# Use the idle x_in buffer for residual tiles 4 and 5 in the final drain frame

A Trainium2 kernel in raw Bass, reviewed for correctness before it was run.

## The reference

~~~python
import numpy as np
import jax
import jax.numpy as jnp
def _softmax(x, axis=-1):
    return jax.nn.softmax(x, axis=axis)
def _gelu(x):
    return jax.nn.gelu(x, approximate=True)
def _silu(x):
    return jax.nn.silu(x)
def _sigmoid(x):
    return jax.nn.sigmoid(x)
def _layernorm(x, axis=-1, eps=1e-05):
    m = jnp.mean(x, axis=axis, keepdims=True)
    v = jnp.var(x, axis=axis, keepdims=True)
    return (x - m) / jnp.sqrt(v + eps)
def _scatter_add(tgt, idx, src, axis=0):
    return tgt.at[idx].add(src)
def _segment_sum(src, seg, n):
    return jax.ops.segment_sum(src, seg, n)
kernel_name = 'mk_adj_resnorm_d2_adj_r2_97401a'
def setup_inputs(seed: int=0):
    np.random.seed(seed)
    _w = jnp.asarray
    def _rec_inputs():
        import jax
        import jax.numpy as jnp
        _gk = jax.random.key(seed)
        x = -0.0001538 + 1 * jax.random.normal(jax.random.fold_in(_gk, 1), (8, 1024, 384), jnp.float32)
        _a = jax.random.bernoulli(jax.random.fold_in(_gk, 2), 0.00390625, (8, 1024, 1024))
        _a = jnp.logical_or(_a, jnp.swapaxes(_a, -1, -2))
        _a = jnp.logical_or(_a, jnp.eye(1024, dtype=bool))
        _af = _a.astype(jnp.float32)
        _af = _af * jax.random.uniform(jax.random.fold_in(_gk, 3), (8, 1024, 1024), jnp.float32, 0.05, 4.42607)
        adj = _af
        return (x, adj)
    x, adj = _rec_inputs()
    def _L0_gnn_setup():
        import jax, jax.numpy as jnp
        import numpy as np
        NUM_HEADS = 12
        HIDDEN = 384
        HEAD = HIDDEN // NUM_HEADS
        B, N = (16, 256)
        key = jax.random.key(seed)
        ks = jax.random.split(key, 9)
        s = 0.02
        return {'x': jax.random.normal(ks[0], (B, N, HIDDEN), jnp.float32), 'spatial_encoding': jax.random.normal(ks[1], (B, N, N), jnp.float32), 'edge_encoding': jax.random.normal(ks[2], (B, N, N), jnp.float32), 'Wq': jax.random.normal(ks[3], (HIDDEN, HIDDEN), jnp.float32) * s, 'Wk': jax.random.normal(ks[4], (HIDDEN, HIDDEN), jnp.float32) * s, 'Wv': jax.random.normal(ks[5], (HIDDEN, HIDDEN), jnp.float32) * s, 'bv': jax.random.normal(ks[6], (HIDDEN,), jnp.float32) * s, 'Wo': jax.random.normal(ks[7], (HIDDEN, HIDDEN), jnp.float32) * s, 'bo': jax.random.normal(ks[8], (HIDDEN,), jnp.float32) * s}
    _L0_gnn_all = _L0_gnn_setup()
    _L0_gnn_in = {k: v for k, v in _L0_gnn_all.items() if k in ('Wq', 'Wk', 'Wv', 'bv', 'Wo', 'bo')}
    del _L0_gnn_all
    def _L1_gnn_setup():
        import jax, jax.numpy as jnp
        import numpy as np
        NUM_HEADS = 12
        HIDDEN = 384
        HEAD = HIDDEN // NUM_HEADS
        SCALE = HIDDEN ** (-0.5)
        key = jax.random.key(seed)
        ks = jax.random.split(key, 8)
        B, N = (16, 256)
        std = HIDDEN ** (-0.5)
        return {'x': jax.random.normal(ks[0], (B, N, HIDDEN), dtype=jnp.float32), 'encoding_bias': jax.random.normal(ks[1], (B, N, N), dtype=jnp.float32), 'Wq': jax.random.normal(ks[2], (HIDDEN, HIDDEN), dtype=jnp.float32) * std, 'Wk': jax.random.normal(ks[3], (HIDDEN, HIDDEN), dtype=jnp.float32) * std, 'Wv': jax.random.normal(ks[4], (HIDDEN, HIDDEN), dtype=jnp.float32) * std, 'bv': jax.random.normal(ks[5], (HIDDEN,), dtype=jnp.float32) * 0.01, 'Wo': jax.random.normal(ks[6], (HIDDEN, HIDDEN), dtype=jnp.float32) * std, 'bo': jax.random.normal(ks[7], (HIDDEN,), dtype=jnp.float32) * 0.01}
    _L1_gnn_all = _L1_gnn_setup()
    _L1_gnn_in = {k: v for k, v in _L1_gnn_all.items() if k in ('Wq', 'Wk', 'Wv', 'bv', 'Wo', 'bo')}
    del _L1_gnn_all
    return {'x': x, 'adj': adj, 'L0_gnn_Wq': _L0_gnn_in['Wq'], 'L0_gnn_Wk': _L0_gnn_in['Wk'], 'L0_gnn_Wv': _L0_gnn_in['Wv'], 'L0_gnn_bv': _L0_gnn_in['bv'], 'L0_gnn_Wo': _L0_gnn_in['Wo'], 'L0_gnn_bo': _L0_gnn_in['bo'], 'L1_gnn_Wq': _L1_gnn_in['Wq'], 'L1_gnn_Wk': _L1_gnn_in['Wk'], 'L1_gnn_Wv': _L1_gnn_in['Wv'], 'L1_gnn_bv': _L1_gnn_in['bv'], 'L1_gnn_Wo': _L1_gnn_in['Wo'], 'L1_gnn_bo': _L1_gnn_in['bo']}
def reference(x, adj, L0_gnn_Wq, L0_gnn_Wk, L0_gnn_Wv, L0_gnn_bv, L0_gnn_Wo, L0_gnn_bo, L1_gnn_Wq, L1_gnn_Wk, L1_gnn_Wv, L1_gnn_bv, L1_gnn_Wo, L1_gnn_bo):
    import jax
    import jax.numpy as jnp
    def _L0_gnn_ref(x, spatial_encoding, edge_encoding, Wq, Wk, Wv, bv, Wo, bo):
        import jax, jax.numpy as jnp
        import numpy as np
        NUM_HEADS = 12
        HIDDEN = 384
        HEAD = HIDDEN // NUM_HEADS
        B, N = (16, 256)
        b, n, h = x.shape
        scale = jnp.asarray(HIDDEN, x.dtype) ** (-0.5)
        q = (x @ Wq.T).reshape(b, n, NUM_HEADS, HEAD)
        k = (x @ Wk.T).reshape(b, n, NUM_HEADS, HEAD)
        v = (x @ Wv.T + bv).reshape(b, n, NUM_HEADS, HEAD)
        bias = (spatial_encoding + edge_encoding)[:, None]
        scores = jnp.einsum('bqhd,bkhd->bhqk', q, k) * scale + bias
        row_nonzero = jnp.any(scores != 0, axis=-1, keepdims=True)
        scores = jnp.where(row_nonzero, scores, -jnp.inf)
        p = jax.nn.softmax(scores, axis=-1)
        p = jnp.nan_to_num(p)
        out = jnp.einsum('bhqk,bkhd->bqhd', p, v).reshape(b, n, h)
        return out @ Wo.T + bo
    def _L1_gnn_ref(x, encoding_bias, Wq, Wk, Wv, bv, Wo, bo):
        import jax, jax.numpy as jnp
        import numpy as np
        NUM_HEADS = 12
        HIDDEN = 384
        HEAD = HIDDEN // NUM_HEADS
        SCALE = HIDDEN ** (-0.5)
        B, N, _ = x.shape
        q = (x @ Wq.T).reshape(B, N, NUM_HEADS, HEAD)
        k = (x @ Wk.T).reshape(B, N, NUM_HEADS, HEAD)
        v = (x @ Wv.T + bv).reshape(B, N, NUM_HEADS, HEAD)
        a = jnp.einsum('bnhd,bmhd->bhnm', q, k) * SCALE + encoding_bias[:, None, :, :]
        pad_mask = jnp.all(a == 0, axis=-1)
        a = jnp.where(pad_mask[..., None], -jnp.inf, a)
        a = jax.nn.softmax(a, axis=-1)
        a = jnp.nan_to_num(a)
        o = jnp.einsum('bhnm,bmhd->bnhd', a, v).reshape(B, N, HIDDEN)
        return o @ Wo.T + bo
    x = _layernorm(x + _L0_gnn_ref(x, adj, adj, L0_gnn_Wq, L0_gnn_Wk, L0_gnn_Wv, L0_gnn_bv, L0_gnn_Wo, L0_gnn_bo), axis=-1)
    x = _layernorm(x + _L1_gnn_ref(x, adj, L1_gnn_Wq, L1_gnn_Wk, L1_gnn_Wv, L1_gnn_bv, L1_gnn_Wo, L1_gnn_bo), axis=-1)
    return x
_drawn_inputs = setup_inputs
def setup_inputs(seed=0):
    import zlib
    import numpy as np
    out = dict(_drawn_inputs(seed))
    spreads = {}
    factors = {'L0_gnn_Wq': 8.0,
     'L0_gnn_Wk': 8.0,
     'L0_gnn_bv': 4.729,
     'L1_gnn_bv': 5.127,
     'L1_gnn_bo': 5.658}
    for name, (base, spread) in spreads.items():
        noise = np.random.default_rng([zlib.crc32(name.encode()), seed]).standard_normal(out[name].shape)
        drawn = base * np.exp(spread * noise) if base else spread * noise
        out[name] = jnp.asarray(drawn.astype(out[name].dtype))
    for name, factor in factors.items():
        out[name] = (out[name] * factor).astype(out[name].dtype)
    return out
~~~

## The kernel before

This version passed the check below.

~~~python
from contextlib import ExitStack
import concourse.bass as bass
from concourse import mybir
P = 128
LAYERS, BATCH, TOKENS, HIDDEN, HEADS = 2, 8, 1024, 384, 12
HEAD = HIDDEN // HEADS
STEPS = LAYERS * BATCH
KT = HIDDEN // P
TILES = TOKENS // P
GROUP = P // HEAD
GROUPS = HEADS // GROUP
HALF = TOKENS // 2
CHUNK = 2 * GROUP
CHUNKS = GROUPS * TILES // 2
CHUNKS_OF_GROUP = CHUNKS // GROUPS
ITEMS = CHUNKS * CHUNK
ITEMS_OF_GROUP = ITEMS // GROUPS
PAIR_Q = 2 * P
RING = 3
EPS = 1e-5
SCALE = float(HIDDEN) ** -0.5
F32 = mybir.dt.float32
F32R = mybir.dt.float32r
ACT = mybir.ActivationFunctionType
ALU = mybir.AluOpType
PT_RING = 12
PIECES = 4
PIECE = TILES // PIECES
SLOT_SUM = CHUNK + 3
SLOT_INVERSE = SLOT_SUM + PIECES - 1
SLOT_NORM = SLOT_INVERSE + 1
TIMETABLE = {("V", t): [(5 + t, 2)] * 3 for t in range(TILES)}
TIMETABLE |= {("X", t): [(slot - ITEMS, 1)] for t, slot in enumerate((45, 46, 50, 51, 58, 59, 62, 63))}
TIMETABLE |= {("O", t): at for t, at in enumerate((
    [(80, 2), (81, 1), (81, 1)], [(82, 2), (83, 1), (83, 2)], [(89, 2), (90, 1), (90, 2)],
    [(95, 1), (95, 2), (95, 2)], [(111, 2), (112, 1), (112, 2)], [(121, 1), (121, 2), (122, 1)],
    [(123, 1), (123, 2), (124, 1)], [(129, 2), (130, 1), (130, 2)]))}
TIMETABLE |= {("P", n): at for n, at in enumerate((
    [(64 - ITEMS, 2), (65 - ITEMS, 1), (66 - ITEMS, 1)], [(73 - ITEMS, 1), (74 - ITEMS, 1), (79 - ITEMS, 1)],
    [(71 - ITEMS, 1), (71 - ITEMS, 2), (72 - ITEMS, 1)], [(87 - ITEMS, 1), (87 - ITEMS, 2), (88 - ITEMS, 1)],
    [(0, 2), (1, 1), (2, 1)], [(17, 2), (18, 1), (19, 1)],
    [(23, 1), (23, 2), (24, 1)], [(31, 1), (31, 2), (32, 1)],
    [(39, 1), (39, 2), (40, 1)], [(47, 1), (48, 1), (49, 1)],
    [(41, 1), (41, 2), (42, 1)], [(55, 1), (56, 1), (57, 1)]))}
PROJECTED = sorted(range(4 * GROUPS), key=lambda n: TIMETABLE["P", n])
SLOT_STACK = [-28, -12, -16, 0, 3, 20, 25, 33, 41, 52, 48, 64]
HEAD_STACK = 2
SLOT_RES = [74, 76, 86, 88, 105, 113, 117, 127]
SLOT_BIAS = [77, 78, 88, 93, 108, 116, 120, 129]
SLOT_X = [38, 38, 47, 47, 52, 52, 60, 60]
SLOT_W_V, SLOT_W_QK = 59 - ITEMS, [43 - ITEMS, 91 - ITEMS, 14]
TAIL = 38
def turns_of_frame():
    turns = []
    for (kind, index), pieces in TIMETABLE.items():
        off = -(pieces[0][0] // ITEMS)
        assert pieces[-1][0] // ITEMS == -off
        turns.append(([(slot + ITEMS * off, window) for slot, window in pieces], kind, index, off))
    turns.sort()
    assert all(a[0][-1] <= b[0][0] for a, b in zip(turns, turns[1:]))
    return turns
TURNS = turns_of_frame()
assert all(pieces[-1][1] == 1 for pieces, kind, index, off in TURNS if kind == "P")
BEFORE = sum(1 for t in TURNS if t[3] == 1) - sum(1 for t in TURNS if t[3] == -1)
class Frame:
    def __init__(self, pair, odd, first=0, last=0):
        self.pair, self.odd = pair, odd
        self.f = 2 * pair + odd if isinstance(pair, int) else None
        f = self.f
        self.prev = f is None or f > 0
        self.cur = f is None or 0 <= f < STEPS
        self.next = f is None or f < STEPS - 1
        self.slots = ITEMS if f is None or f < STEPS else TAIL
    def count(self, per_step, n):
        return self.pair * (2 * per_step) + (self.odd * per_step + n)
    def has(self, off):
        return (self.prev, self.cur, self.next)[off + 1]
    def turn(self, kind, index, off=0):
        at = next(n for n, t in enumerate(TURNS) if t[1] == kind and t[2] == index)
        frame_off = off - TURNS[at][3]
        if self.f is None:
            return self.count(len(TURNS), frame_off * len(TURNS) + BEFORE + at + 1)
        return sum(1 for f in range(-1, self.f + frame_off + 1)
                   for t in (TURNS if f < self.f + frame_off else TURNS[:at + 1]) if 0 <= f + t[3] < STEPS)
    def projection(self, index, off):
        return self.count(4 * GROUPS, 4 * GROUPS * off + PROJECTED.index(index) + 1)
    def pieces_at(self, slot, window):
        found = []
        for pieces, kind, index, off in TURNS:
            here = [n for n, at in enumerate(pieces) if at == (slot, window)]
            if here and self.has(off):
                found.append((kind, index, off, here, len(pieces)))
        return found
    def turns_at(self, slot, window):
        return [(k, i, off) for k, i, off, here, n in self.pieces_at(slot, window) if n - 1 in here]
STACK_LAG = (ITEMS_OF_GROUP, ITEMS_OF_GROUP, ITEMS_OF_GROUP // 2, 0)
assert all(slot >= max(TIMETABLE["P", n][-1][0] + 1, ITEMS_OF_GROUP * (n // 4) - STACK_LAG[n % 4])
           for n, slot in enumerate(SLOT_STACK))
def wait(eng, sem, value):
    if not (isinstance(value, int) and value <= 0):
        eng.wait_ge(sem, value)
def settle(eng, fr, counter):
    if fr.f is None:
        eng.sem_inc(counter, 1)
def run_frames(eng, frame_program):
    frame_program(Frame(-1, 1))
    frame_program(Frame(0, 0))
    frame_program(Frame(0, 1))
    with eng.Fori(1, STEPS // 2 - 1) as pair:
        frame_program(Frame(pair, 0))
        frame_program(Frame(pair, 1))
    frame_program(Frame(STEPS // 2 - 1, 0))
    frame_program(Frame(STEPS // 2 - 1, 1))
    frame_program(Frame(STEPS // 2, 0))
def item_of(n):
    chunk = n // CHUNK
    return chunk // CHUNKS_OF_GROUP, (n % CHUNK) // 2, 2 * (chunk % CHUNKS_OF_GROUP) + n % 2
def before(n, lag):
    return (n - lag, 0) if n >= lag else (n - lag + ITEMS, -1)
def build(nc, x, adj, weights, biases, layer_consts, identity, out):
    ctx = ExitStack()
    with ctx:
        def sb(name, shape, dt=F32):
            return ctx.enter_context(nc.sbuf_tensor(name, shape, dt))
        def psum(name, shape):
            return ctx.enter_context(nc.psum_tensor(name, shape, F32))
        def sem(name):
            return ctx.enter_context(nc.semaphore(name))
        ident = sb("ident", [P, P])
        x_in = sb("x_in", [P, 2, HIDDEN])
        x_turned = sb("x_turned", [P, KT, TOKENS])
        w_even = sb("w_even", [P, 2, KT, P])
        w_odd = sb("w_odd", [P, KT * HIDDEN])
        w_v = w_odd[:].rearrange("p (k c) -> p k c", k=KT)
        w_qk = (w_even[:], w_even[:], w_odd[:, 0:2 * KT * P].rearrange("p (w k c) -> p w k c", w=2, k=KT))
        w_o = sb("w_o", [P, KT, HIDDEN])
        bias_v = sb("bias_v", [P, HIDDEN])
        bias_o = sb("bias_o", [P, HIDDEN])
        factors = sb("factors", [P, 5])
        consts = factors[:, 0:4].rearrange("p (b i) -> p b i", b=2)
        minus_half = factors[:, 4:5]
        part_hi = sb("part_hi", [P, 2, HALF], F32R)
        part_lo = sb("part_lo", [P, 2, HALF])
        k_stack = sb("k_stack", [P, 2, GROUP, TOKENS], F32R)
        q_stack = sb("q_stack", [P, 2, GROUP, HALF], F32R)
        adj_sb = sb("adj_sb", [P, TILES, TOKENS])
        probs = sb("probs", [P, RING, TOKENS])
        neg_max = sb("neg_max", [P, 2, CHUNK])
        row_sum = sb("row_sum", [P, 2, CHUNK])
        inverse = sb("inverse", [P, 2, CHUNK])
        guard = sb("guard", [P, 2, CHUNK])
        inverse_wide = sb("inverse_wide", [P, 2, GROUP, HEAD])
        inverse_turned = sb("inverse_turned", [P, PAIR_Q])
        probs_turned = sb("probs_turned", [P, PT_RING, TILES, P])
        values = sb("values", [P, TILES, HIDDEN])
        out_turned = sb("out_turned", [P, GROUPS, TOKENS])
        res = sb("res", [P, 2, HIDDEN])
        layer_stats = sb("layer_stats", [P, 2, 8])
        stats = layer_stats[:, :, 0:6]
        mean_var = layer_stats[:, :, 6:8]
        ps_scores = psum("ps_scores", [P, 2, TOKENS])
        ps_turn = psum("ps_turn", [P, 2, HALF])
        ps_out = psum("ps_out", [P, HALF])
        ps_shared = psum("ps_shared", [P, HALF])
        ident_loaded = sem("ident_loaded")
        x_loaded = [sem(f"x_loaded{i}") for i in range(2)]
        w_even_loaded, w_odd_loaded = sem("w_even_loaded"), sem("w_odd_loaded")
        wo_loaded = sem("wo_loaded")
        consts_loaded = sem("consts_loaded")
        stacked = [sem(f"stacked_{n}") for n in ("k0", "k1", "q0", "q1")]
        stacked_in_head = sem("stacked_in_head")
        adj_loaded = [sem(f"adj_loaded{j}") for j in range(TILES // 2)]
        res_loaded = [sem(f"res_loaded{i}") for i in range(2)]
        shared_filled = sem("shared_filled")
        shared_drained = sem("shared_drained")
        hi_ready = sem("hi_ready")
        lo_ready = sem("lo_ready")
        scores_ready = sem("scores_ready")
        shifted_ready = sem("shifted_ready")
        probs_ready = sem("probs_ready")
        turned_a = sem("turned_a")
        turned_b = sem("turned_b")
        moved_a = sem("moved_a")
        moved_b = sem("moved_b")
        pv_ready = sem("pv_ready")
        out_moved = sem("out_moved")
        inverse_filled = sem("inverse_filled")
        inverse_moved = sem("inverse_moved")
        inverse_ready = sem("inverse_ready")
        guard_step = sem("guard_step")
        wide_ready = sem("wide_ready")
        res_ready = sem("res_ready")
        stats_step = sem("stats_step")
        stats_ready = sem("stats_ready")
        eps_added = sem("eps_added")
        deviation_ready = sem("deviation_ready")
        normed = sem("normed")
        half_set = sem("half_set")
        out_stored = [sem(f"out_stored{i}") for i in range(2)]
        sp_settled, dve_settled, pool_settled = sem("sp_settled"), sem("dve_settled"), sem("pool_settled")
        block = ctx.enter_context(nc.Block())
        def stack_dmas(eng, eng_settled, stacked, fr, index, off):
            g, j = divmod(index, 4)
            buf = j // 2
            group = fr.count(GROUPS, GROUPS * off + g)
            wait(eng, lo_ready, fr.projection(index, off))
            settle(eng, fr, eng_settled)
            wait(eng, scores_ready, fr.count(ITEMS, ITEMS * off + ITEMS_OF_GROUP * g - STACK_LAG[j]))
            settle(eng, fr, eng_settled)
            for block_row in range(4):
                low = block_row % 2 if j >= 2 else block_row // 2
                part = part_lo[:] if low else part_hi[:].bitcast(F32)
                rows = slice(HEAD * block_row, HEAD * (block_row + 1))
                for h in range(GROUP):
                    src = part[HEAD * h:HEAD * (h + 1), buf, :]
                    if j < 2:
                        parity = (GROUPS * (fr.odd + off) + g) % 2
                        dst = k_stack[rows, parity, h, HALF * j:HALF * (j + 1)]
                    else:
                        dst = q_stack[rows, j - 2, h, :]
                    eng.dma_start(dst.bitcast(F32), src).then_inc(stacked[j], 16)
        def split_lo(eng, fr, index, off):
            buf = index % 4 // 2
            eng.wait_ge(hi_ready, fr.projection(index, off))
            eng.tensor_tensor(part_lo[:, buf, :], part_lo[:, buf, :], part_hi[:, buf, :].bitcast(F32),
                                    ALU.subtract).then_inc(lo_ready, 1)
        @block.sync
        def _(sp):
            def sp_wait(fr, sem, value):
                wait(sp, sem, value)
                settle(sp, fr, sp_settled)
            def frame(fr, layer, next_layer):
                def rows(tensor, off, in_layer, t0, n, cols):
                    b = fr.count(1, off - BATCH * in_layer)
                    view = tensor.rearrange("b (t p) c -> p b t c", p=P)
                    return view[:, bass.ds(b, 1), t0:t0 + n, :].rearrange("p b t c -> p (b t) c")
                def x_rows(off, in_layer, t):
                    return rows(out if in_layer else x, off, in_layer, t, 1, HIDDEN)
                def stored_before(off, in_layer):
                    if in_layer:
                        for s in out_stored:
                            sp_wait(fr, s, fr.count(64, 64 * (off - BATCH + 1)))
                for n in range(fr.slots):
                    if fr.cur and n == TAIL - 2:
                        if fr.prev:
                            sp_wait(fr, shared_filled, fr.turn("O", TILES - 1, -1))
                        sp_wait(fr, res_ready, fr.count(TILES, 0))
                        sp.dma_start(w_o[:], weights[layer, 3].rearrange("(k p) o -> p k o", p=P))\
                            .then_inc(wo_loaded, 16)
                        sp.dma_start(bias_o[:], biases[layer, 1].partition_broadcast(P)).then_inc(wo_loaded, 16)
                    if fr.next and n == SLOT_W_V + ITEMS:
                        if fr.cur:
                            sp_wait(fr, shared_filled, fr.turn("P", PROJECTED[-1]))
                        sp.dma_start(w_v, weights[next_layer, 2].rearrange("(k p) o -> p k o", p=P))\
                            .then_inc(w_odd_loaded, 16)
                        sp.dma_start(bias_v[:], biases[next_layer, 0].partition_broadcast(P))\
                            .then_inc(w_odd_loaded, 16)
                    for g, slot in enumerate(SLOT_W_QK):
                        off = -(slot // ITEMS)
                        if n == slot % ITEMS and fr.has(off):
                            if g == 2:
                                sp_wait(fr, shared_filled, fr.turn("V", TILES - 1))
                            elif g == 1:
                                sp_wait(fr, shared_filled, fr.turn("P", 3, 1))
                            elif fr.cur:
                                sp_wait(fr, shared_filled, fr.turn("P", 7))
                            for w in range(2):
                                src = weights[next_layer if off else layer, w].rearrange("(k p) o -> p k o", p=P)
                                sp.dma_start(w_qk[g][:, w], src[:, :, P * g:P * (g + 1)])\
                                    .then_inc(w_odd_loaded if g == 2 else w_even_loaded, 16)
                    if fr.next and n == 12:
                        sp_wait(fr, shifted_ready, fr.count(ITEMS, 0))
                        sp.dma_start(consts[:, 1 - fr.odd, :], layer_consts[next_layer]).then_inc(consts_loaded, 16)
                    for t in range(TILES):
                        if fr.next and n == SLOT_X[t]:
                            if t == 0:
                                stored_before(1, next_layer)
                            if t >= 2:
                                sp_wait(fr, shared_filled, fr.turn("X", t - 2, 1))
                            elif fr.cur:
                                sp_wait(fr, shared_filled, fr.turn("X", TILES - 2 + t, 0))
                            sp.dma_start(x_in[:, t % 2:t % 2 + 1, :], x_rows(1, next_layer, t))\
                                .then_inc(x_loaded[t % 2], 16)
                    for t, slot in enumerate(SLOT_RES):
                        off = -(slot // ITEMS)
                        if slot % ITEMS == n and fr.has(off):
                            if t == 0:
                                stored_before(off, layer)
                            sp_wait(fr, out_stored[t % 2], fr.count(64, 64 * off + 16 * (t // 2)))
                            in_layer = layer if off == 0 or fr.f != BATCH else 0
                            sp.dma_start(res[:, t % 2:t % 2 + 1, :], x_rows(off, in_layer, t)).then_inc(res_loaded[t % 2], 16)
                    for index, slot in enumerate(SLOT_STACK):
                        off = -(slot // ITEMS)
                        if slot % ITEMS == n and fr.has(off) and (index != HEAD_STACK or fr.f != -1):
                            stack_dmas(sp, sp_settled, stacked, fr, index, off)
                    j = (n - 2 * ITEMS_OF_GROUP - CHUNK - 1) // CHUNK if n > ITEMS_OF_GROUP else -1
                    if n % CHUNK == 1 and (0 <= j < 3 and fr.next or n == 1 and fr.cur):
                        off = 1
                        if n == 1:
                            j, off = 3, 0
                        sp_wait(fr, shifted_ready, fr.count(ITEMS, ITEMS * off - ITEMS_OF_GROUP + CHUNK * (j + 1)))
                        in_layer = next_layer if off else layer
                        sp.dma_start(adj_sb[:, 2 * j:2 * j + 2, :], rows(adj, off, in_layer, 2 * j, 2, TOKENS))\
                            .then_inc(adj_loaded[j], 16)
            sp.dma_start(ident[:], identity).then_inc(ident_loaded, 16)
            frame(Frame(-1, 1), 0, 0)
            mid = BATCH // 2
            frame(Frame(0, 0), 0, 0)
            frame(Frame(0, 1), 0, 0)
            with sp.Fori(1, mid - 1) as pair:
                frame(Frame(pair, 0), 0, 0)
                frame(Frame(pair, 1), 0, 0)
            frame(Frame(mid - 1, 0), 0, 0)
            frame(Frame(mid - 1, 1), 0, 1)
            frame(Frame(mid, 0), 1, 1)
            frame(Frame(mid, 1), 1, 1)
            with sp.Fori(mid + 1, STEPS // 2 - 1) as pair:
                frame(Frame(pair, 0), 1, 1)
                frame(Frame(pair, 1), 1, 1)
            frame(Frame(STEPS // 2 - 1, 0), 1, 1)
            frame(Frame(STEPS // 2 - 1, 1), 1, 1)
            frame(Frame(STEPS // 2, 0), 1, 1)
        @block.tensor
        def _(pe):
            def project(fr, index, off, here):
                g, j = divmod(index, 4)
                is_key = j < 2
                if 0 in here:
                    if j == 0:
                        pe.wait_ge((w_even_loaded, w_even_loaded, w_odd_loaded)[g],
                                   fr.count(64, 64 * off + (32, 64, 64)[g]))
                    wait(pe, shared_drained, fr.turn("P", index, off) - 1)
                for k in here:
                    last = nc.tensor.matmul(ps_shared[:], w_qk[g][:, int(is_key), k, :],
                                            x_turned[:, k, HALF * (j % 2):HALF * (j % 2 + 1)],
                                            start=(k == 0), stop=(k == KT - 1))
                return last
            def turn_x(fr, t, off):
                pe.wait_ge(x_loaded[t % 2], fr.count(64, 64 * off + 16 * (t // 2 + 1)))
                wait(pe, shared_drained, fr.turn("X", t, off) - 1)
                for k in range(KT):
                    last = nc.tensor.transpose(ps_shared[:, P * k:P * (k + 1)], x_in[:, t % 2, P * k:P * (k + 1)],
                                               ident[:])
                return last
            def make_values(fr, t, here):
                if 0 in here:
                    if t == 0:
                        pe.wait_ge(w_odd_loaded, fr.count(64, 32))
                    wait(pe, shared_drained, fr.turn("V", t) - 1)
                for k in here:
                    last = nc.tensor.matmul(ps_shared[:, 0:HIDDEN], x_turned[:, k, P * t:P * (t + 1)], w_v[:, k, :],
                                            start=(k == 0), stop=(k == KT - 1))
                return last
            def project_out(fr, t, off, here):
                if 0 in here:
                    if t == 0:
                        pe.wait_ge(wo_loaded, fr.count(32, 32 * (off + 1)))
                    pe.wait_ge(out_moved, fr.count(CHUNKS, CHUNKS * off + 2 * CHUNKS_OF_GROUP + t // 2 + 1))
                    wait(pe, shared_drained, fr.turn("O", t, off) - 1)
                for k in here:
                    last = nc.tensor.matmul(ps_shared[:, 0:HIDDEN], out_turned[:, k, P * t:P * (t + 1)], w_o[:, k, :],
                                            start=(k == 0), stop=(k == GROUPS - 1))
                return last
            def turn_inverse(fr, c, off):
                pe.wait_ge(wide_ready, fr.count(CHUNKS, CHUNKS * off + c + 1))
                for q in range(2):
                    last = nc.tensor.transpose(ps_out[:, PAIR_Q + P * q:PAIR_Q + P * (q + 1)],
                                               inverse_wide[:, q].rearrange("p h d -> p (h d)"), ident[:])
                last.then_inc(inverse_filled, 1)
            def scores(fr, n):
                g, h, qt = item_of(n)
                group = fr.count(GROUPS, g + 1)
                if n % ITEMS_OF_GROUP == 0:
                    for s in stacked[0:3]:
                        pe.wait_ge(s, group * (16 * 4 * GROUP))
                if n % ITEMS_OF_GROUP == ITEMS_OF_GROUP // 2:
                    pe.wait_ge(stacked[3], group * (16 * 4 * GROUP))
                wait(pe, shifted_ready, fr.count(ITEMS, n - 1))
                parity = (GROUPS * fr.odd + g) % 2
                for half in range(2):
                    last = nc.tensor.matmul(ps_scores[:, n % 2, HALF * half:HALF * (half + 1)],
                                            q_stack[:, qt // 4, h, P * (qt % 4):P * (qt % 4 + 1)],
                                            k_stack[:, parity, h, HALF * half:HALF * (half + 1)],
                                            start=True, stop=True)
                last.then_inc(scores_ready, 1)
            def turn_probs(fr, n, off):
                pe.wait_ge(probs_ready, fr.count(ITEMS, ITEMS * off + n + 1))
                for half, (moved, turned) in enumerate(((moved_a, turned_a), (moved_b, turned_b))):
                    wait(pe, moved, fr.count(ITEMS, ITEMS * off + n))
                    for k in range(TILES // 2):
                        last = nc.tensor.transpose(ps_turn[:, half, P * k:P * (k + 1)],
                                                   probs[:, n % RING, HALF * half + P * k:HALF * half + P * (k + 1)],
                                                   ident[:])
                    last.then_inc(turned, 1)
            def weighted_sum(fr, c, off, piece):
                g = c // CHUNKS_OF_GROUP
                if piece == 0:
                    pe.wait_ge(moved_a, fr.count(ITEMS, ITEMS * off + CHUNK * (c + 1)))
                    pe.wait_ge(moved_b, fr.count(ITEMS, ITEMS * off + CHUNK * (c + 1)))
                    wait(pe, out_moved, fr.count(CHUNKS, CHUNKS * off + c))
                if c == 0:
                    pe.wait_ge(shared_drained, fr.turn("V", PIECE * piece + PIECE - 1))
                for k in range(PIECE * piece, PIECE * (piece + 1)):
                    for h in range(GROUP):
                        col = P * g + HEAD * h
                        item = (CHUNK * c + 2 * h) % PT_RING
                        last = nc.tensor.matmul(ps_out[HEAD * h:HEAD * (h + 1), 0:PAIR_Q], values[:, k, col:col + HEAD],
                                                probs_turned[:, item:item + 2, k, :],
                                                start=(k == 0), stop=(k == TILES - 1))
                if piece == PIECES - 1:
                    last.then_inc(pv_ready, 1)
            def shared_turns(fr, n, window):
                for kind, index, off, here, pieces in fr.pieces_at(n, window):
                    if kind == "P":
                        last = project(fr, index, off, here)
                    if kind == "X":
                        last = turn_x(fr, index, off)
                    if kind == "V":
                        last = make_values(fr, index, here)
                    if kind == "O":
                        last = project_out(fr, index, off, here)
                    if pieces - 1 in here:
                        last.then_inc(shared_filled, 1)
            def frame(fr):
                for n in range(fr.slots):
                    if fr.cur:
                        scores(fr, n)
                    for piece in range(PIECES):
                        item, off = before(n, SLOT_SUM + piece)
                        if item % CHUNK == 0 and fr.has(off) and (fr.cur or off == -1) and item < ITEMS:
                            weighted_sum(fr, item // CHUNK, off, piece)
                            if piece == PIECES - 1:
                                turn_inverse(fr, item // CHUNK, off)
                    shared_turns(fr, n, 1)
                    item, off = before(n, 2)
                    if fr.has(off) and (fr.cur or off == -1):
                        turn_probs(fr, item, off)
                    shared_turns(fr, n, 2)
            pe.wait_ge(ident_loaded, 16)
            run_frames(pe, frame)
        @block.scalar
        def _(act):
            def move_projected(fr, index, off):
                j = index % 4
                group = fr.count(GROUPS, GROUPS * off + index // 4)
                act.wait_ge(shared_filled, fr.turn("P", index, off))
                wait(act, stacked[j ^ 1], (group + j % 2) * (16 * 4 * GROUP))
                if j == 2:
                    act.wait_ge(consts_loaded, fr.count(16, 16 * (off + 1)))
                scale = 1.0 if j < 2 else consts[:, (fr.odd + off) % 2, 1:2]
                nc.scalar.activation(part_lo[:, j // 2, :], ps_shared[:], ACT.Identity, scale=scale)\
                    .then_inc(shared_drained, 1)
            def split_hi(fr, index, off):
                buf = index % 4 // 2
                act.wait_ge(shared_drained, fr.turn("P", index, off))
                nc.scalar.activation(part_hi[:, buf, :], part_lo[:, buf, :], ACT.Copy).then_inc(hi_ready, 1)
            def move_x(fr, t, off):
                act.wait_ge(shared_filled, fr.turn("X", t, off))
                nc.scalar.activation(x_turned[:, :, P * t:P * (t + 1)],
                                     ps_shared[:, 0:HIDDEN].rearrange("p (k c) -> p k c", k=KT), ACT.Copy)\
                    .then_inc(shared_drained, 1)
            def move_inverse(fr, c, off):
                act.wait_ge(inverse_filled, fr.count(CHUNKS, CHUNKS * off + c + 1))
                nc.scalar.activation(inverse_turned[:], ps_out[:, PAIR_Q:2 * PAIR_Q], ACT.Copy).then_inc(inverse_moved, 1)
            def exponentials(fr, n):
                c = n // CHUNK
                act.wait_ge(shifted_ready, fr.count(ITEMS, n + 1))
                if n % CHUNK == 0:
                    wait(act, wide_ready, fr.count(CHUNKS, c - 1))
                col = n % CHUNK
                nc.scalar.activation(probs[:, n % RING, :], probs[:, n % RING, :], ACT.Exp,
                                     bias=neg_max[:, c % 2, col:col + 1], scale=-1.0,
                                     accum_out=row_sum[:, c % 2, col:col + 1]).then_inc(probs_ready, 1)
            def move_turned(fr, n, off):
                act.wait_ge(turned_a, fr.count(ITEMS, ITEMS * off + n + 1))
                if n % GROUP == 0:
                    wait(act, pv_ready, fr.count(CHUNKS, CHUNKS * off + (n - PT_RING) // CHUNK + 1))
                nc.scalar.activation(probs_turned[:, n % PT_RING, 0:TILES // 2, :],
                                     ps_turn[:, 0, :].rearrange("p (k q) -> p k q", q=P), ACT.Copy)\
                    .then_inc(moved_a, 1)
            def shared_turns(fr, n, window):
                for kind, index, off in fr.turns_at(n, window):
                    if kind == "P":
                        move_projected(fr, index, off)
                    if kind == "X":
                        move_x(fr, index, off)
            def frame(fr):
                for n in range(fr.slots):
                    shared_turns(fr, n, 1)
                    item, off = before(n, 2)
                    if fr.has(off) and (fr.cur or off == -1):
                        move_turned(fr, item, off)
                    if fr.cur:
                        exponentials(fr, n)
                    item, off = before(n, SLOT_INVERSE)
                    if item % CHUNK == 0 and fr.has(off) and (fr.cur or off == -1):
                        move_inverse(fr, item // CHUNK, off)
                    for kind, index, off in fr.turns_at(n, 1):
                        if kind == "P":
                            split_hi(fr, index, off)
                    shared_turns(fr, n, 2)
            run_frames(act, frame)
        @block.vector
        def _(dve):
            def shift(fr, n):
                c = n // CHUNK
                g, h, qt = item_of(n)
                if n == 0:
                    dve.wait_ge(consts_loaded, fr.count(16, 16))
                if g == 0 and n % CHUNK == 0:
                    dve.wait_ge(adj_loaded[c], fr.count(16, 16))
                if n % CHUNK == 0:
                    wait(dve, wide_ready, fr.count(CHUNKS, c - 1))
                dve.wait_ge(scores_ready, fr.count(ITEMS, n + 1))
                wait(dve, turned_b, fr.count(ITEMS, n + 1 - RING))
                settle(dve, fr, dve_settled)
                col = n % CHUNK
                nc.vector.tensor_tensor_reduce(out=probs[:, n % RING, :], in0=ps_scores[:, n % 2, :],
                                               in1=adj_sb[:, qt, :], scale=consts[:, fr.odd, 0:1], scalar=3.0e38,
                                               op0=ALU.add, op1=ALU.min,
                                               accum_out=neg_max[:, c % 2, col:col + 1]).then_inc(shifted_ready, 1)
            def invert(fr, c, off):
                dve.wait_ge(probs_ready, fr.count(ITEMS, ITEMS * off + CHUNK * (c + 1)))
                wait(dve, wide_ready, fr.count(CHUNKS, CHUNKS * off + c - 1))
                nc.vector.reciprocal(inverse[:, c % 2, :], row_sum[:, c % 2, :]).then_inc(inverse_ready, 1)
            def move_values(fr, t):
                if t == 0:
                    dve.wait_ge(w_odd_loaded, fr.count(64, 32))
                dve.wait_ge(shared_filled, fr.turn("V", t))
                nc.vector.tensor_tensor(values[:, t, :], ps_shared[:, 0:HIDDEN], bias_v[:], ALU.add)\
                    .then_inc(shared_drained, 1)
            def move_turned(fr, n, off):
                dve.wait_ge(turned_b, fr.count(ITEMS, ITEMS * off + n + 1))
                if n % GROUP == 0:
                    wait(dve, pv_ready, fr.count(CHUNKS, CHUNKS * off + (n - PT_RING) // CHUNK + 1))
                nc.vector.tensor_copy(probs_turned[:, n % PT_RING, TILES // 2:TILES, :],
                                      ps_turn[:, 1, :].rearrange("p (k q) -> p k q", q=P)).then_inc(moved_b, 1)
            def normalise(fr, c, off):
                g, q0 = c // CHUNKS_OF_GROUP, PAIR_Q * (c % CHUNKS_OF_GROUP)
                dve.wait_ge(pv_ready, fr.count(CHUNKS, CHUNKS * off + c + 1))
                dve.wait_ge(inverse_moved, fr.count(CHUNKS, CHUNKS * off + c + 1))
                nc.vector.tensor_tensor(out_turned[:, g, q0:q0 + PAIR_Q], ps_out[:, 0:PAIR_Q], inverse_turned[:],
                                        ALU.mult).then_inc(out_moved, 1)
            def residual(fr, t, off):
                done = fr.count(TILES, TILES * off + t + 1)
                dve.wait_ge(shared_filled, fr.turn("O", t, off))
                dve.wait_ge(res_ready, done)
                nc.vector.tensor_tensor(res[:, t % 2, :], ps_shared[:, 0:HIDDEN], res[:, t % 2, :], ALU.add)\
                    .then_inc(shared_drained, 1)
            def mean_and_variance(fr, t, off):
                dve.wait_ge(shared_drained, fr.turn("O", t, off))
                nc.vector.bn_stats(stats[:, t % 2, :], res[:, t % 2, :]).then_inc(stats_step, 1)
                dve.wait_ge(stats_step, fr.count(TILES, TILES * off + t + 1))
                settle(dve, fr, dve_settled)
                nc.vector.bn_aggr(mean_var[:, t % 2, :], stats[:, t % 2, :]).then_inc(stats_ready, 1)
            def layernorm(fr, t, off):
                dve.wait_ge(deviation_ready, fr.count(TILES, TILES * off + t + 1))
                settle(dve, fr, dve_settled)
                nc.vector.tensor_scalar(res[:, t % 2, :], res[:, t % 2, :], mean_var[:, t % 2, 0:1],
                                        mean_var[:, t % 2, 1:2], ALU.subtract, ALU.mult).then_inc(normed, 1)
            def shared_turns(fr, n, window):
                for kind, index, off in fr.turns_at(n, window):
                    if kind == "V":
                        move_values(fr, index)
                    if kind == "O":
                        residual(fr, index, off)
            def frame(fr):
                for n in range(fr.slots):
                    if fr.cur:
                        shift(fr, n)
                    item, off = before(n, CHUNK + 1)
                    if n % CHUNK == 1 and fr.has(off) and (fr.cur or off == -1):
                        invert(fr, item // CHUNK, off)
                    if fr.f == -1:
                        for kind, index, off in fr.turns_at(n, 1):
                            if kind == "P":
                                split_lo(dve, fr, index, off)
                    item, off = before(n, SLOT_NORM)
                    if item % CHUNK == 0 and fr.has(off) and (fr.cur or off == -1):
                        normalise(fr, item // CHUNK, off)
                    shared_turns(fr, n, 1)
                    item, off = before(n, 2)
                    if fr.has(off) and (fr.cur or off == -1):
                        move_turned(fr, item, off)
                    for t in range(TILES):
                        last = TIMETABLE["O", t][-1][0]
                        for at, program in ((last + 2, mean_and_variance), (last + 3, layernorm)):
                            if at % ITEMS == n and fr.has(-(at // ITEMS)):
                                program(fr, t, -(at // ITEMS))
                    shared_turns(fr, n, 2)
            run_frames(dve, frame)
        @block.gpsimd
        def _(pool):
            GUARD_STEPS = 5
            def widen(fr, c, off):
                base = fr.count(CHUNKS, CHUNKS * off + c) * GUARD_STEPS
                ones, keep = guard[:, 0, :], guard[:, 1, :]
                pool.wait_ge(inverse_ready, fr.count(CHUNKS, CHUNKS * off + c + 1))
                settle(pool, fr, pool_settled)
                nc.gpsimd.tensor_scalar(ones, row_sum[:, c % 2, :], float(TOKENS), -1.0, ALU.is_equal, ALU.mult)\
                    .then_inc(guard_step, 1)
                settle(pool, fr, pool_settled)
                nc.gpsimd.tensor_scalar(keep, neg_max[:, c % 2, :], 0.0, None, ALU.is_equal)\
                    .then_inc(guard_step, 1)
                pool.wait_ge(guard_step, base + 2)
                nc.gpsimd.tensor_tensor(keep, ones, keep, ALU.mult).then_inc(guard_step, 1)
                pool.wait_ge(guard_step, base + 3)
                settle(pool, fr, pool_settled)
                nc.gpsimd.tensor_scalar(ones, keep, 1.0, None, ALU.add).then_inc(guard_step, 1)
                pool.wait_ge(guard_step, base + 4)
                nc.gpsimd.tensor_tensor(keep, ones, inverse[:, c % 2, :], ALU.mult).then_inc(guard_step, 1)
                pool.wait_ge(guard_step, base + 5)
                wait(pool, inverse_filled, fr.count(CHUNKS, CHUNKS * off + c))
                settle(pool, fr, pool_settled)
                nc.gpsimd.tensor_copy(inverse_wide[:],
                                      keep.rearrange("p (h q) -> p q h", q=2).unsqueeze(3)
                                      .broadcast_to([P, 2, GROUP, HEAD])).then_inc(wide_ready, 1)
            def add_bias(fr, t, off):
                if t == 0:
                    pool.wait_ge(wo_loaded, fr.count(32, 32 * (off + 1)))
                pool.wait_ge(res_loaded[t % 2], fr.count(64, 64 * off + 16 * (t // 2 + 1)))
                nc.gpsimd.tensor_tensor(res[:, t % 2, :], res[:, t % 2, :], bias_o[:], ALU.add).then_inc(res_ready, 1)
            def deviation(fr, t, off):
                done = fr.count(TILES, TILES * off + t + 1)
                pool.wait_ge(stats_ready, done)
                settle(pool, fr, pool_settled)
                nc.gpsimd.tensor_scalar(mean_var[:, t % 2, 1:2], mean_var[:, t % 2, 1:2], EPS, None, ALU.add)\
                    .then_inc(eps_added, 1)
                pool.wait_ge(eps_added, done)
                nc.gpsimd.tensor_tensor(mean_var[:, t % 2, 1:2], mean_var[:, t % 2, 1:2], minus_half, ALU.pow)\
                    .then_inc(deviation_ready, 1)
            def store(fr, t, off):
                pool.wait_ge(normed, fr.count(TILES, TILES * off + t + 1))
                rows = out.rearrange("s (t p) c -> p s t c", p=P)[:, bass.ds(fr.count(1, off), 1), t, :]
                pool.dma_start(rows, res[:, t % 2:t % 2 + 1, :]).then_inc(out_stored[t % 2], 16)
            def frame(fr):
                for n in range(fr.slots):
                    for kind, index, off in fr.turns_at(n, 1):
                        if kind == "P" and fr.f != -1:
                            split_lo(pool, fr, index, off)
                        if kind == "P" and fr.f == -1:
                            if index == HEAD_STACK:
                                stack_dmas(pool, pool_settled, [stacked_in_head] * 4, fr, index, off)
                                pool.wait_ge(stacked_in_head, 16 * 4 * GROUP)
                                pool.sem_inc(stacked[HEAD_STACK], 16 * 4 * GROUP)
                    item, off = before(n, CHUNK + 1)
                    if n % CHUNK == 1 and fr.has(off) and (fr.cur or off == -1):
                        widen(fr, item // CHUNK, off)
                    for t in range(TILES):
                        last = TIMETABLE["O", t][-1][0]
                        for at, program in ((last + 2, deviation), (last + 3, store), (SLOT_BIAS[t], add_bias)):
                            if at % ITEMS == n and fr.has(-(at // ITEMS)):
                                program(fr, t, -(at // ITEMS))
            nc.gpsimd.memset(minus_half, -0.5).then_inc(half_set, 1)
            pool.wait_ge(half_set, 1)
            run_frames(pool, frame)
            for s in out_stored:
                pool.wait_ge(s, 16 * STEPS * TILES // 2)
def kernel(x, adj, L0_gnn_Wq, L0_gnn_Wk, L0_gnn_Wv, L0_gnn_bv, L0_gnn_Wo, L0_gnn_bo,
           L1_gnn_Wq, L1_gnn_Wk, L1_gnn_Wv, L1_gnn_bv, L1_gnn_Wo, L1_gnn_bo):
    import numpy as np
    import concourse.bacc as bacc
    from concourse.bass_utils import run_bass_kernel_spmd
    weights = np.stack([np.stack([np.asarray(w).T for w in layer]) for layer in
                        ((L0_gnn_Wq, L0_gnn_Wk, L0_gnn_Wv, L0_gnn_Wo), (L1_gnn_Wq, L1_gnn_Wk, L1_gnn_Wv, L1_gnn_Wo))])
    biases = np.stack([np.stack([np.asarray(b) for b in layer]) for layer in
                       ((L0_gnn_bv, L0_gnn_bo), (L1_gnn_bv, L1_gnn_bo))])
    layer_consts = np.array([[[-f, SCALE / f]] * P for f in (2.0, 1.0)], np.float32)
    arrays = {"x": np.asarray(x), "adj": np.asarray(adj), "weights": np.ascontiguousarray(weights),
              "biases": np.ascontiguousarray(biases), "layer_consts": layer_consts,
              "identity": np.eye(P, dtype=np.float32)}
    nc = bacc.Bacc("TRN2", target_bir_lowering=False, num_devices=1)
    args = [nc.dram_tensor(f"in_{n}", a.shape, mybir.dt.from_np(a.dtype), kind="ExternalInput").ap()
            for n, a in arrays.items()]
    out = nc.dram_tensor("out", (STEPS, TOKENS, HIDDEN), F32, kind="ExternalOutput").ap()
    build(nc, *args, out)
    r = run_bass_kernel_spmd(nc, [{f"in_{n}": a for n, a in arrays.items()}], core_ids=[0])
    return r.results[0]["out"][BATCH:]
~~~

## The change

In the last frame no further step is projected, so `x_in` is idle. The change lends its two slots to residual tiles 4 and 5 through `tile_of`, giving the drain four residual buffers instead of two. The loads of tiles 4 to 7 then wait for a store one round older (`lag = 2`), so they can be issued earlier and the tail of the kernel shortens. Every other frame keeps the two-slot `res` ring.

~~~diff
--- before.py
+++ after.py
@@ -48,8 +48,9 @@
 SLOT_RES = [74, 76, 86, 88, 105, 113, 117, 127]
 SLOT_BIAS = [77, 78, 88, 93, 108, 116, 120, 129]
 SLOT_X = [38, 38, 47, 47, 52, 52, 60, 60]
 SLOT_W_V, SLOT_W_QK = 59 - ITEMS, [43 - ITEMS, 91 - ITEMS, 14]
+TAIL_TILES = (4, 5)
 TAIL = 38
 def turns_of_frame():
     turns = []
     for (kind, index), pieces in TIMETABLE.items():
@@ -197,8 +198,10 @@
         normed = sem("normed")
         half_set = sem("half_set")
         out_stored = [sem(f"out_stored{i}") for i in range(2)]
         sp_settled, dve_settled, pool_settled = sem("sp_settled"), sem("dve_settled"), sem("pool_settled")
+        def tile_of(fr, t):
+            return x_in if fr.f == STEPS and t in TAIL_TILES else res
         block = ctx.enter_context(nc.Block())
         def stack_dmas(eng, eng_settled, stacked, fr, index, off):
             g, j = divmod(index, 4)
             buf = j // 2
@@ -285,11 +288,12 @@
                         off = -(slot // ITEMS)
                         if slot % ITEMS == n and fr.has(off):
                             if t == 0:
                                 stored_before(off, layer)
-                            sp_wait(fr, out_stored[t % 2], fr.count(64, 64 * off + 16 * (t // 2)))
+                            lag = 2 if fr.f == STEPS and t >= TAIL_TILES[0] else 1
+                            sp_wait(fr, out_stored[t % 2], fr.count(64, 64 * off + 16 * (t // 2 + 1 - lag)))
                             in_layer = layer if off == 0 or fr.f != BATCH else 0
-                            sp.dma_start(res[:, t % 2:t % 2 + 1, :], x_rows(off, in_layer, t)).then_inc(res_loaded[t % 2], 16)
+                            sp.dma_start(tile_of(fr, t)[:, t % 2:t % 2 + 1, :], x_rows(off, in_layer, t)).then_inc(res_loaded[t % 2], 16)
                     for index, slot in enumerate(SLOT_STACK):
                         off = -(slot // ITEMS)
                         if slot % ITEMS == n and fr.has(off) and (index != HEAD_STACK or fr.f != -1):
                             stack_dmas(sp, sp_settled, stacked, fr, index, off)
@@ -544,20 +548,20 @@
             def residual(fr, t, off):
                 done = fr.count(TILES, TILES * off + t + 1)
                 dve.wait_ge(shared_filled, fr.turn("O", t, off))
                 dve.wait_ge(res_ready, done)
-                nc.vector.tensor_tensor(res[:, t % 2, :], ps_shared[:, 0:HIDDEN], res[:, t % 2, :], ALU.add)\
+                nc.vector.tensor_tensor(tile_of(fr, t)[:, t % 2, :], ps_shared[:, 0:HIDDEN], tile_of(fr, t)[:, t % 2, :], ALU.add)\
                     .then_inc(shared_drained, 1)
             def mean_and_variance(fr, t, off):
                 dve.wait_ge(shared_drained, fr.turn("O", t, off))
-                nc.vector.bn_stats(stats[:, t % 2, :], res[:, t % 2, :]).then_inc(stats_step, 1)
+                nc.vector.bn_stats(stats[:, t % 2, :], tile_of(fr, t)[:, t % 2, :]).then_inc(stats_step, 1)
                 dve.wait_ge(stats_step, fr.count(TILES, TILES * off + t + 1))
                 settle(dve, fr, dve_settled)
                 nc.vector.bn_aggr(mean_var[:, t % 2, :], stats[:, t % 2, :]).then_inc(stats_ready, 1)
             def layernorm(fr, t, off):
                 dve.wait_ge(deviation_ready, fr.count(TILES, TILES * off + t + 1))
                 settle(dve, fr, dve_settled)
-                nc.vector.tensor_scalar(res[:, t % 2, :], res[:, t % 2, :], mean_var[:, t % 2, 0:1],
+                nc.vector.tensor_scalar(tile_of(fr, t)[:, t % 2, :], tile_of(fr, t)[:, t % 2, :], mean_var[:, t % 2, 0:1],
                                         mean_var[:, t % 2, 1:2], ALU.subtract, ALU.mult).then_inc(normed, 1)
             def shared_turns(fr, n, window):
                 for kind, index, off in fr.turns_at(n, window):
                     if kind == "V":
@@ -618,9 +622,9 @@
             def add_bias(fr, t, off):
                 if t == 0:
                     pool.wait_ge(wo_loaded, fr.count(32, 32 * (off + 1)))
                 pool.wait_ge(res_loaded[t % 2], fr.count(64, 64 * off + 16 * (t // 2 + 1)))
-                nc.gpsimd.tensor_tensor(res[:, t % 2, :], res[:, t % 2, :], bias_o[:], ALU.add).then_inc(res_ready, 1)
+                nc.gpsimd.tensor_tensor(tile_of(fr, t)[:, t % 2, :], tile_of(fr, t)[:, t % 2, :], bias_o[:], ALU.add).then_inc(res_ready, 1)
             def deviation(fr, t, off):
                 done = fr.count(TILES, TILES * off + t + 1)
                 pool.wait_ge(stats_ready, done)
                 settle(pool, fr, pool_settled)
@@ -631,9 +635,9 @@
                     .then_inc(deviation_ready, 1)
             def store(fr, t, off):
                 pool.wait_ge(normed, fr.count(TILES, TILES * off + t + 1))
                 rows = out.rearrange("s (t p) c -> p s t c", p=P)[:, bass.ds(fr.count(1, off), 1), t, :]
-                pool.dma_start(rows, res[:, t % 2:t % 2 + 1, :]).then_inc(out_stored[t % 2], 16)
+                pool.dma_start(rows, tile_of(fr, t)[:, t % 2:t % 2 + 1, :]).then_inc(out_stored[t % 2], 16)
             def frame(fr):
                 for n in range(fr.slots):
                     for kind, index, off in fr.turns_at(n, 1):
                         if kind == "P" and fr.f != -1:
~~~

## The check

The check is the build for the chip, then a run in the instruction-level simulator with its race detector on. The run must end, and the outputs must be finite and agree with the reference within bounds. The ways it can end:

A. it passes
B. a data race: two accesses to the same memory (SBUF, PSUM or DRAM) that nothing orders, a PSUM bank conflict among them
C. a semaphore race: a wait that different increments can meet, or an increment or clear that is not ordered with a wait and can change what the wait sees
D. deadlock or hang: instructions wait on each other for ever, whether the build finds the cycle, the simulator stops, or the run times out
E. NaN or inf turns up in an output or on the way
F. wrong values: finite, but they differ from the reference by more than the check allows
G. a read of memory that was never written or still holds another tile's data, or an access out of bounds
H. the build refuses the kernel: no space, an operand or instruction that the hardware rules do not allow, or a check of the builder such as low-precision accumulation
I. the chip stops the program with an error

## The review, before the run

Only `Frame(8, 0)` has `f == STEPS`; loop frames have `f` None. Its residual-tile work is the end of step 15: tiles 4 to 7 in full, plus the statistics, layernorm and store of tile 3.

**x_in reuse: safe.** Its last loads are step 15's x tiles, issued in frame 14. PE reads them in the X turns of frame 14. In frame 15, at slot 36, SP runs `sp_wait(fr, shared_filled, fr.turn("O", TILES - 1, -1))`, a later turn than every X. The new writes are therefore ordered after those reads.

**res reuse: right under the intended count.** Tile 6 reuses tile 2's slot and waits for `out_stored[0]` >= 1024-64+32 = 992, meaning tiles 0 and 2. Tile 7 does the same on `out_stored[1]`. Loader, bias, residual, statistics, layernorm and store all use `tile_of`, and the slices have the same shape.

**stats and mean_var by parity: safe.** Pool waits for `normed` of tile t-2 in `store` before it issues `add_bias` of tile t. DVE waits for that `res_ready` before the residual and statistics of tile t. The ring does not rely on the removed store wait.

**res_loaded: least trust.** There are still two semaphores, one per parity. Before the change, the load of tile t waited for the store of t-2. That store follows the load of t-2, so each semaphore had one load in flight. The change removes that order:

- In frame 15, tile 3's load waits for `out_stored[1]` >= 960+16 = 976. In frame 16, tile 5's load waits for 1024-64+16*(2+1-2) = 976, the same value, already met.
- Tile 4's wait is also 976 on `out_stored[0]`, which tile 2's load already required.
- Between these loads SP has no other wait. Frame 15 has `next` False and frame 16 has `cur` and `next` False, so no stack, adjacency, weight or x work remains. SP issues the loads of tiles 3, 4 and 5 back to back.
- Tiles 3 and 5 both increment `res_loaded[1]`, from 976 towards 992 and 1008. Pool's `add_bias` for tile 3 waits for 960+32 = 992. Sixteen increments drawn from either load, or a mixture, can meet it.
- Tiles 2 and 4 do the same on `res_loaded[0]` with wait 992. Tiles 4 and 6 do it with wait 1008, because tile 6's load waits only for tile 2's store.

The Trainium skill's page on DMA says that completion is not FIFO per issuing engine, and that two DMAs in flight on one semaphore can let a wait pass early. The shared SP queue therefore does not close this.

**out_stored: the same fault.** Tile 4's store can be issued while tile 2's is still in flight, since tile 4's chain now needs only tile 0's store. Tile 6's wait for 992 can then be met by tile 4's increments, and its load could overwrite `res[:, 0]` under tile 2's store. Tiles 3 and 5 are alike. Pool's final wait is for the full total of 1024 and is safe.

The rest of the kernel avoids this pattern. `adj_loaded` has one semaphore per pair of tiles, and `x_loaded` reloads only after PE has consumed the earlier tile. In `stack_dmas`, the stack semaphores are held back by the `stacked[j ^ 1]` wait in `move_projected`.

**Deadlock: none found.** The waits are only weaker, and the order in each engine is unchanged.

**Numerics and build: unchanged.** With in-order completions the values would be right. A data race or wrong values are less likely to be reported first than the ambiguous semaphore waits. The main route to a pass is a detector that takes one queue's DMAs as completing in order.

A 0.19, B 0.06, C 0.70, D 0.01, E 0.01, F 0.01, G 0.01, H 0.01, I 0.00

Forecast: C

## The result

The version failed with a semaphore race.

~~~text
SemaphoreRace: SP (I-4175) increments semaphore 116:res_loaded0 from 992 to 1008 and is not ordered after Pool (I-27171)'s wait for it >= 992, which can be met by SP (I-4171) (incremented it to 992) and also by this update: on hardware the wait may pass after either.
~~~

## The repair

A later version passed the same check. Against the failing version:

~~~diff
--- before.py
+++ after.py
@@ -197,10 +197,16 @@
         deviation_ready = sem("deviation_ready")
         normed = sem("normed")
         half_set = sem("half_set")
+        tail_stored = [sem(f"tail_stored{i}") for i in range(2)]
         out_stored = [sem(f"out_stored{i}") for i in range(2)]
         sp_settled, dve_settled, pool_settled = sem("sp_settled"), sem("dve_settled"), sem("pool_settled")
         def tile_of(fr, t):
             return x_in if fr.f == STEPS and t in TAIL_TILES else res
+        def loaded(fr, t, off):
+            if tile_of(fr, t) is x_in:
+                return x_loaded[t % 2], 16 * (STEPS * TILES // 2 + 1)
+            fewer = 1 if fr.f == STEPS and t > TAIL_TILES[1] else 0
+            return res_loaded[t % 2], fr.count(64, 64 * off + 16 * (t // 2 + 1 - fewer))
         block = ctx.enter_context(nc.Block())
         def stack_dmas(eng, eng_settled, stacked, fr, index, off):
             g, j = divmod(index, 4)
@@ -292,7 +298,7 @@
                             lag = 2 if fr.f == STEPS and t >= TAIL_TILES[0] else 1
                             sp_wait(fr, out_stored[t % 2], fr.count(64, 64 * off + 16 * (t // 2 + 1 - lag)))
                             in_layer = layer if off == 0 or fr.f != BATCH else 0
-                            sp.dma_start(tile_of(fr, t)[:, t % 2:t % 2 + 1, :], x_rows(off, in_layer, t)).then_inc(res_loaded[t % 2], 16)
+                            sp.dma_start(tile_of(fr, t)[:, t % 2:t % 2 + 1, :], x_rows(off, in_layer, t)).then_inc(loaded(fr, t, off)[0], 16)
                     for index, slot in enumerate(SLOT_STACK):
                         off = -(slot // ITEMS)
                         if slot % ITEMS == n and fr.has(off) and (index != HEAD_STACK or fr.f != -1):
@@ -622,7 +628,7 @@
             def add_bias(fr, t, off):
                 if t == 0:
                     pool.wait_ge(wo_loaded, fr.count(32, 32 * (off + 1)))
-                pool.wait_ge(res_loaded[t % 2], fr.count(64, 64 * off + 16 * (t // 2 + 1)))
+                pool.wait_ge(*loaded(fr, t, off))
                 nc.gpsimd.tensor_tensor(tile_of(fr, t)[:, t % 2, :], tile_of(fr, t)[:, t % 2, :], bias_o[:], ALU.add).then_inc(res_ready, 1)
             def deviation(fr, t, off):
                 done = fr.count(TILES, TILES * off + t + 1)
@@ -636,7 +642,8 @@
             def store(fr, t, off):
                 pool.wait_ge(normed, fr.count(TILES, TILES * off + t + 1))
                 rows = out.rearrange("s (t p) c -> p s t c", p=P)[:, bass.ds(fr.count(1, off), 1), t, :]
-                pool.dma_start(rows, tile_of(fr, t)[:, t % 2:t % 2 + 1, :]).then_inc(out_stored[t % 2], 16)
+                stored = tail_stored[t % 2] if tile_of(fr, t) is x_in else out_stored[t % 2]
+                pool.dma_start(rows, tile_of(fr, t)[:, t % 2:t % 2 + 1, :]).then_inc(stored, 16)
             def frame(fr):
                 for n in range(fr.slots):
                     for kind, index, off in fr.turns_at(n, 1):
@@ -659,7 +666,9 @@
             pool.wait_ge(half_set, 1)
             run_frames(pool, frame)
             for s in out_stored:
-                pool.wait_ge(s, 16 * STEPS * TILES // 2)
+                pool.wait_ge(s, 16 * (STEPS * TILES // 2 - 1))
+            for s in tail_stored:
+                pool.wait_ge(s, 16)
 def kernel(x, adj, L0_gnn_Wq, L0_gnn_Wk, L0_gnn_Wv, L0_gnn_bv, L0_gnn_Wo, L0_gnn_bo,
            L1_gnn_Wq, L1_gnn_Wk, L1_gnn_Wv, L1_gnn_bv, L1_gnn_Wo, L1_gnn_bo):
     import numpy as np
~~~

## Which parts matter

Each of these was run through the same check:

- only the part of the repair at lines 200 to 200 (from `out_stored = [sem(f"out_stored{i}") for i in range(2)]`) of the failing version: failed with a semaphore race, as before
- only the part of the repair at lines 204 to 204 (from `block = ctx.enter_context(nc.Block())`) of the failing version: failed with a semaphore race, as before
- the repair without its part at lines 295 to 295 (from `sp.dma_start(tile_of(fr, t)[:, t % 2:t % 2 + 1, :], x_rows(off, in_lay`) of the failing version: failed with a semaphore race, as before
- the repair without its part at lines 625 to 625 (from `pool.wait_ge(res_loaded[t % 2], fr.count(64, 64 * off + 16 * (t // 2 +`) of the failing version: deadlocked ("DeadlockException: Deadlock detected! / simulate(): machine quiescent with 27 timeline(s) still parked — deadlock: /   core 0 I-16705: parked on DeviceAcquire { device: Engine { engine: PE, component: WAIT_STAGE }, role: OTHER, parts: DeviceParts { mask: 65535, mode: 0 } }")
- the repair without its part at lines 639 to 639 (from `pool.dma_start(rows, tile_of(fr, t)[:, t % 2:t % 2 + 1, :]).then_inc(o`) of the failing version: failed with a semaphore race ("SemaphoreRace: Pool (I-27217) increments semaphore 145:out_stored0 from 992 to 1008 and is not ordered after SP (I-4179)'s wait for it >= 992, which can be met by Pool (I-27189) (incremented it to 992) and also by this update: on hardware the wait may pass after either.")
- the repair without its part at lines 662 to 662 (from `pool.wait_ge(s, 16 * STEPS * TILES // 2)`) of the failing version: deadlocked ("DeadlockException: Deadlock detected! / simulate(): machine quiescent with 5 timeline(s) still parked — deadlock: /   core 0 I-27243: parked on SemWait { wait: SyncWait { sync_type: semaphore, id: 145, ant_name: Some("out_stored0"), wait_mode: sem_ge_imm, wait_value: Some(1024), wait_reg: None }, receive_overhead_ns: 8 }")

## Why

**The fault.** Tiles 4 and 5 were given their own buffers, but their loads kept the two per-parity semaphores. The load still ends in `.then_inc(res_loaded[t % 2], 16)`. Pool's `add_bias` still waits on the same semaphore by count. What had kept two loads from being in flight together on one semaphore was the wait before the load, and `lag = 2` weakened it.

**The arithmetic.** In step 15 `res_loaded[0]` starts at 960.

- Tile 0's load takes it to 976, tile 2's to 992 and tile 4's to 1008.
- The reported Pool wait for 992 is therefore tile 2's `add_bias`. SP (I-4171) is tile 2's load and SP (I-4175) is tile 4's.
- Before the change, tile 4's load waited for `out_stored[0]` >= 992, which is tile 2's store. Pool issues that store only after tile 2's `add_bias` has waited, so tile 4's increment came after the wait.
- With `lag = 2` the wait is 1024-64+16*(2+1-2) = 976. Tile 2's load already required 976, so tile 4's load waits for nothing new.
- SP can then issue it while tile 2's load is in flight and Pool has not yet passed its wait. Either load's increments can meet 992, as the message states.

**A second fault of the same kind** lies in `out_stored`. Tile 6's load waits for 992, meaning tile 2's store, but tile 4's store also counts there. With the rest of the repair in place and only the store line left out, the run fails on exactly this. Pool (I-27217) raises `out_stored0` from 992 to 1008, unordered with the wait of SP (I-4179).

**The repair.** It moves tiles 4 and 5 off the shared semaphores: their loads to `x_loaded`, which has no other increments left by then, and their stores to new ones.

- `loaded` sends their loads to `x_loaded`, waiting for 16*(64+1) = 1040. The x loads end at 1024 on each parity. SP's earlier wait for `fr.turn("O", TILES - 1, -1)` puts the new increments after PE's x waits.
- `fewer` lowers the counts of tiles 6 and 7 to 1008. Tile 6's load still waits for tile 2's store, so its increment follows tile 2's `add_bias`.
- The stores of tiles 4 and 5 go to `tail_stored`, and the final waits become 16*(64-1) = 1008 plus 16.

This is a cure: each of these waits now counts only transfers that are ordered with it, and the overlap the change wanted is kept.

**What the part runs show.**

- Adding only the `tail_stored` definition or only the `loaded` helper still fails with the race. Neither is used on its own.
- Without the load line the race returns, because tile 4 still increments `res_loaded[0]`.
- Without the Pool wait line the run deadlocks. In code order, tile 6's load on SP makes the last increment of `res_loaded[0]`, to 1008. Tile 6's `add_bias` on Pool then waits for 1024, which nothing supplies. This is inferred from the counts; the printed line names only a parked PE instruction, and the residuals that need `res_ready` would block PE in turn.
- Without the final-wait line, Pool's closing wait parks on `out_stored0` at 1024. Its last store brings the semaphore only to 1008.

The four edits at points of use are each shown to be needed, and they use the two definitions. The closing wait on `tail_stored` was not left out by itself.

**Not settled.** No run shows wrong values, nor a report for tiles 3 and 5 or for tiles 4 and 6. Undoing `lag = 2` and `tile_of` restores the version that passed, at the cost of the overlap.

## On a chip

The fault can do harm on a chip: the Trainium skill's page on DMA bandwidth and descriptors says that two DMAs in flight on one semaphore can let a wait pass before the earlier one has fully landed, and it reports stale partitions seen on trn2. Here Pool could add the bias to parts of `res` that tile 2's load has not yet written, or, through `out_stored`, a load could overwrite a tile still being stored. Whether the timing of this kernel would bring it about is not shown.

## The review in hindsight

The review was right. The deciding step was to evaluate the new `out_stored` wait with numbers and see that it was "the same value, already met". It then checked that "Between these loads SP has no other wait". From that it followed that two loads can be in flight on one completion semaphore, and it refused the shared SP queue as an ordering.

It worked the case out first for tiles 3 and 5. The tool reported the pair it named next: "Tiles 2 and 4 do the same on `res_loaded[0]` with wait 992".

Its second finding, that tile 6's wait for 992 on `out_stored` can be met by tile 4's store, was confirmed by the run of the repair without the store line.

It also judged the reuse of `x_in` safe through the wait on the last O turn. The passing repair keeps that reuse.

## What to carry to other kernels

When a change deepens a buffer ring, count the semaphores as well as the slots: a wait for part of the count can be met by a later transfer in flight on the same completion semaphore, so check that each later transfer on it is ordered after that wait or after the completion of all the transfers that it counts. When a wait before a DMA is loosened, evaluate the new value. If an earlier wait on the same engine already required it, the wait adds no order, and the order after the consumer of the previous transfer has to come from elsewhere. Check loads and stores separately, and when increments move to another semaphore, adjust every later absolute count on both semaphores, the final waits included, or a wait can park for ever or pass early.
